# A change to a kernel

A Trainium2 kernel in raw Bass. Each change is traced through the code before it is run; then its result is given, and at the end why.

## The inputs

From the reference program:

~~~python
kernel_name = 'mk_gnn_preln_d2_gnn_r64_4d40ad'
~~~

The reference program's inputs, by name, type and shape:

~~~text
x: float32 [100000, 64]
src: int32 [25000]
dst: int32 [25000]
edge_attr_8: float32 [25000, 8]
L0_gnn_Wq: float32 [64, 64]
L0_gnn_Wk: float32 [64, 64]
L0_gnn_Wv: float32 [64, 64]
L1_gnn_W1l: float32 [64, 128]
L1_gnn_b1: float32 [128]
L1_gnn_W1r: float32 [64, 128]
L1_gnn_W2l: float32 [128, 64]
L1_gnn_b2: float32 [64]
L1_gnn_W2r: float32 [128, 64]
~~~

## The kernel

This version passes the check below. Parts that the changes do not touch are left out, as marked.

~~~python
import concourse.bass as bass
from concourse import mybir
from contextlib import ExitStack
import math
N, E, D, HEADS, HID = 100000, 25000, 64, 4, 128
HD = D // HEADS
P = 128
COLS = -(-E // P)
TILES = 4
ROUNDS = COLS // TILES
W = D + HEADS
PAD_KEY = N + TILES * P
WHOLE = P - 16
TABLE = -(-(PAD_KEY + 1) // (ROUNDS * P // 4)) * (ROUNDS * P // 4)
EPS = 1e-5
ROWS = 16
CHUNK = P * ROWS
FULL = N // CHUNK
TAIL = (N - FULL * CHUNK) // ROWS
TAIL_WHOLE = TAIL // 16 * 16
PAST = (FULL + 1) * CHUNK
NB = 4
LEAD = 3
EARLY = range(NB, 2 * NB + 1)
LATE = 3 * NB
THIN, BARE = 4, 2
RING = 2 * NB
LEADS = [3 + e // 16 for e in range(ROUNDS)]
ZW = TABLE * W // (ROUNDS * P)
ZA = TABLE * D // (ROUNDS * P)
assert COLS == ROUNDS * TILES and FULL + 1 == ROUNDS and FULL * CHUNK + TAIL * ROWS == N and (FULL + 1) * CHUNK <= TABLE
assert TABLE * W % (ROUNDS * P) == 0 == TABLE * D % (ROUNDS * P)
LO = 256
HI = (N - 1) // LO + 1
HIST_TILES = 10
HIST_ROUNDS = -(-COLS // HIST_TILES)
FIND_TILES = 7
FIND_FROM = HIST_ROUNDS + 1
FINDS = COLS // FIND_TILES
assert FINDS * FIND_TILES == COLS and FIND_FROM + FINDS <= ROUNDS
R8 = 8
UNITS = 2 * (FULL + 1)
DIRECT = 24
PLACES = 14
KEPT = ROUNDS - 1 + PLACES
LAST = UNITS - DIRECT - KEPT
NX = 12
V_ROWS = R8 - 3
X_AHEAD = 6
AHEAD = 26
ALIKE, MORE = 6, 16
EDGE_AT = [DIRECT - 2 + e + max(e - ALIKE, 0) * MORE // (ROUNDS - 1 - ALIKE) for e in range(ROUNDS)]
assert DIRECT % 2 == KEPT % 2 == LAST % 2 == NX % 2 == PLACES % 2 == 0 and LAST <= NX and len(set(EDGE_AT)) == ROUNDS
def pieces(j):
    return j * (j + 1) // 2 * P
def gnn_kernel(nc, x, src, dst, Wq, Wk, Wv, W1l, b1, W1r, W2l, b2, W2r, out):
    fp32, bf16, i32 = mybir.dt.float32, mybir.dt.bfloat16, mybir.dt.int32
    ALU, ACT, AX = mybir.AluOpType, mybir.ActivationFunctionType, mybir.AxisListType
    V, A, T = nc.vector, nc.scalar, nc.tensor
    ctx = ExitStack()
    with ctx:
        def sb(name, shape, dt=fp32):
            return ctx.enter_context(nc.sbuf_tensor(name, shape, dt))
        def pb(name, shape, dt=fp32):
            return ctx.enter_context(nc.psum_tensor(name, shape, dt))
        def sem(name):
            return ctx.enter_context(nc.semaphore(name))
        def two(make, name, *shape):
            return [make(f"{name}{n}", *shape) for n in range(2)]
        def ring(make, name, *shape):
            return [make(f"{name}{n}", *shape) for n in range(NB)]
        att_sums = nc.dram_tensor("att_sums", [TABLE, W], fp32).ap()
        agg_sums = nc.dram_tensor("agg_sums", [TABLE, D], fp32).ap()
        x1_dram = nc.dram_tensor("x1_dram", [TABLE, D], fp32).ap()
        key_dram = nc.dram_tensor("key_dram", [2 * COLS, P], fp32).ap()
        lo_dram = nc.dram_tensor("lo_dram", [COLS, P], bf16).ap()
# ... lines 77 to 79 left out
        def place(*shape):
            nonlocal taken
            n = math.prod(shape)
            taken += n
            assert taken <= PLACES * R8 * D
            names = "abc"[:len(shape)]
            return places[:, taken - n:taken].rearrange(f"p ({' '.join(names)}) -> p {' '.join(names)}", **dict(zip(names, shape))) \
                if len(shape) > 1 else places[:, taken - n:taken]
# ... lines 88 to 148 left out
        keyT = free[:, at:at + 4 * P].rearrange("p (a w) -> p a w", a=4)
# ... lines 150 to 166 left out
        mean2 = sb("mean2", [P, ROWS])
        diff = sb("diff", [P, ROWS])
        ssq = sb("ssq", [P, ROWS])
        ssq2 = sb("ssq2", [P, ROWS])
        logv = sb("logv", [P, ROWS])
        rstd = sb("rstd", [P, ROWS])
        shift = sb("shift", [P, R8])
        both_r = two(sb, "both_r", [P, TILES])
        half_r = two(sb, "half_r", [P, TILES])
        weight = sb("weight", [P, TILES, HEADS])
        x_pair = [t[:].rearrange("p (j e d) -> p j e d", e=2, d=D) for t in got]
        att_got = [t[:, 0:TILES * W].rearrange("p (t w) -> p t w", w=W) for t in got]
        catT = two(sb, "catT", [P, 4 * P])
        gT = two(sb, "gT", [P, 4 * P])
        h_mid, h_pair = (t[:].rearrange("p (j e d) -> p j e d", e=2, d=D) for t in gT)
        x_mid = [t[:, :, 0, :] for t in (h_mid, h_pair)]
        hT = catT[0]
        att = sb("att", [P, TILES, HEADS])
        att_c = sb("att_c", [P, TILES, HEADS])
        z_inv = sb("z_inv", [P, TILES, HEADS])
        parts = sb("parts", [P, 3, TILES * D])
        h_e = [parts[:, n].rearrange("p (t d) -> p t d", d=D) for n in range(2)]
        upper = parts[:].rearrange("p k c -> p (k c)").bitcast(bf16).rearrange("p (k c two) -> p k c two", k=3, two=2)[:, :, :, 1]
        upper_of = upper.rearrange("p k (t d) -> p t k d", d=D)
        zn = sb("zn", [P, ROWS, HEADS])
        area = sb("area", [P, (NX + 2 * NB) * R8 * D])
        assert NB * ROWS * (D + W) <= (NX + 2 * NB) * R8 * D
        xb = [area[:, n * ROWS * D:(n + 1) * ROWS * D].rearrange("p (r d) -> p r d", d=D) for n in range(NB)]
        tb = [area[:, NB * ROWS * D + n * ROWS * W:NB * ROWS * D + (n + 1) * ROWS * W].rearrange("p (r w) -> p r w", w=W) for n in range(NB)]
        HALF = R8 * D
        xa = [area[:, n * HALF:(n + 1) * HALF].rearrange("p (r d) -> p r d", d=D) for n in range(NX)]
        cat = [area[:, (NX + 2 * n) * HALF:(NX + 2 * n + 2) * HALF].rearrange("p (r e d) -> p r e d", e=2, d=D) for n in range(NB)]
        bank = pb("bank", [P, 8, 512])
        HT, SUMS = bank[:, 1, :], [bank[:, 4, :], bank[:, 5, :]]
        QKV = bank[:, 2:4, 0:6 * D].rearrange("p a (t w) -> p a t w", t=2)
        HIST, KEYS_T = bank[:, 6:8, :], bank[:, 6, :]
        CATT, G = bank[:, 0:2, :], [bank[:, 2, :], bank[:, 3, :]]
        UPTO, N_ATT, E_ATT = bank[:, 0, :], bank[:, 2:4, :].rearrange("p a (r d) -> p (a r) d", d=D), bank[:, 6, 0:TILES * D].rearrange("p (t d) -> p t d", d=D)
        MSG, Y = bank[:, 4, 0:TILES * D], [bank[:, 6, :], bank[:, 7, :]]
        AT = (0, 3, 1, 2)
        PARTS = bank[:, 4:6, :].rearrange("p a w -> p (a w)")[:, TILES * D:]
        s_w, s_keys = sem("weights_in"), sem("edges_in")
        s_fill, s_mask, s_ones = sem("filled"), sem("masks_made"), sem("constants_set")
        s_plain, s_upto = sem("masks_filled"), sem("upto_in_psum")
        s_z0, s_z1, s_out = sem("att_sums_zeroed"), sem("agg_sums_zeroed"), sem("out_begun")
        x_rows_ready = sem("x_rows_ready")
        s_b2, s_b2all = sem("b2_ready"), sem("b2_repeated")
        v_step, a_step = sem("vector_step"), sem("scalar_step")
        parts_ready, partsT, partsT_copied, parts_out = sem("parts_ready"), sem("partsT_done"), sem("partsT_copied"), sem("parts_stored")
        low_ready, high_ready, hist_done = sem("low_ready"), sem("high_ready"), sem("hist_done")
        hist_copied, hist_split = sem("hist_copied"), sem("hist_split")
        lo_row_in = two(sem, "lo_row_in")
        lowT_ready, find_done, found_read = sem("lowT_ready"), sem("find_done"), sem("found_read")
        key_flat, key_rows_out = sem("keys_flat"), sem("key_rows_stored")
        key_row_in = two(sem, "key_row_in")
        same_done, sum_done = sem("same_done"), sem("sum_done")
        sums_ready, row_ready = sem("sums_ready"), sem("sum_row_ready")
        scattered, round_begun = sem("scattered"), sem("round_begun")
        waits_met = sem("waits_met")
        got_early = [sem(f"got_x_early{n}") for n in range(len(EARLY))]
        got_x, got_att, got_agg = ring(sem, "got_x"), ring(sem, "got_att"), two(sem, "got_agg")
        agg_here = sem("agg_batches_here")
        mean_ready, ssq_ready, rstd_ready = sem("mean_ready"), sem("ssq_ready"), sem("rstd_ready")
        h_ready, hT_done, hT_copied = sem("h_ready"), sem("hT_done"), sem("hT_copied")
        qkv_done, q_copied, att_ready, exp_ready = sem("qkv_done"), sem("q_copied"), sem("att_ready"), sem("exp_ready")
        vals_ready, kept_x, kept_h = sem("vals_ready"), sem("kept_x"), sem("kept_h")
        xm_ready, he_ready = sem("x_centred"), sem("h_edge_ready")
        loaded = [sem(f"chunk_loaded{n}") for n in range(NB)]
        stored = [sem(f"chunk_stored{n}") for n in range(NB)]
        x1_ready = sem("x1_ready")
        x1_in = [sem(f"x1_in{n}") for n in range(NX)]
        agg_in = ring(sem, "agg_in")
        direct_out = [sem(f"direct_stored{n}") for n in range(NX)]
        shift_ready, rest_ready, cat_ready, y_read, msg_ready = sem("shift_ready"), sem("rest_of_cat_ready"), sem("cat_ready"), sem("y_read"), sem("messages_ready")
        catT_done, catT_copied, g_done, g_ready, w2_done = sem("catT_done"), sem("catT_copied"), sem("g_done"), sem("g_ready"), sem("w2_done")
        kept_out = sem("kept_added")
        last_out = [sem(f"last_added{n}") for n in range(NX // 2)]
        def chunk_of(t):
            return t[0:FULL * CHUNK, :].rearrange("(c p r) w -> c p (r w)", p=P, r=ROWS), \
                t[FULL * CHUNK:N, :].rearrange("(p r) w -> p (r w)", r=ROWS)
        def all_chunks_of(t):
            return t[0:(FULL + 1) * CHUNK, :].rearrange("(c p r) w -> c p (r w)", p=P, r=ROWS)
        def unit_of(t, u):
            return all_chunks_of(t)[u // 2][:, u % 2 * R8 * D:(u % 2 + 1) * R8 * D]
        def kept_at(t, n):
            if t < PLACES:
                return places[:, t * R8 * D:(t + n) * R8 * D]
            return big[:, (t - PLACES) * R8 * D:(t - PLACES + n) * R8 * D]
        def bcast(col, inner):
            return col.unsqueeze(len(col.shape)).broadcast_to([*col.shape, inner])
        def pair_of(i):
            if i in EARLY:
                return x_early[i - NB], got_early[i - NB], 128
            elsewhere = len([e for e in EARLY if e < i and e % NB == i % NB])
            return x_pair[i % NB], got_x[i % NB], (i // NB + 1 - elsewhere) * 128
        def hist_tiles(i):
            return range(HIST_TILES * i, min(HIST_TILES * (i + 1), COLS))
        def node_group(s, q):
            return 2 * s + len([a for a in EDGE_AT if a < s]) + q
        def edge_group(e):
            return 2 * (EDGE_AT[e] + 1) + e
        def edge_behind(s):
            return EDGE_AT.index(s) if s in EDGE_AT else None
        def key_row_of(b):
            flat = key_dram.rearrange("c p -> (c p)")[b * TILES * P:(b + 1) * TILES * P]
            return flat.rearrange("(a n) -> a n", a=1).broadcast_to([P, TILES * P])
        ALL = UNITS
        SAGE, OUT = ROUNDS, 2 * ROUNDS
        block = ctx.enter_context(nc.Block())
        @block.sync
        def _(sp):
            last = E - (P - 1) * COLS
            flat = src_key[:].rearrange("p a b -> p (a b)")
            sp.wait_ge(s_fill, 1)
            for a, z in ((0, WHOLE), (WHOLE, P - 1)):
                sp.dma_start(flat[a:z, :], src[a * COLS:z * COLS].rearrange("(p c) -> p c", c=COLS)).then_inc(s_keys, 16)
            sp.dma_start(flat[P - 1:P, 0:last], src[(P - 1) * COLS:E].rearrange("(p c) -> p c", p=1)).then_inc(s_keys, 16)
            sp.wait_ge(s_fill, 3)
            for to, of in ((wqkv[0:D, 0:D], Wq), (wqkv[D:P, D:2 * D], Wk), (wqkv[D:P, 2 * D:3 * D], Wv),
                           (w1[0:D, :], W1l), (w1[D:P, :], W1r), (w2l[:, :], W2l), (w2r[:, :], W2r),
                           (b1c[:, :], b1.rearrange("(p a) -> p a", a=1)),
                           (b2f[:, :], b2.rearrange("(a n) -> a n", a=1).broadcast_to([3, D])),
                           (b2w, b2.rearrange("(a n) -> a n", a=1).broadcast_to([P, D]))):
                sp.dma_start(to, of).then_inc(s_w, 16)
            sp.wait_ge(s_fill, 4)
            att_flat, agg_flat = (t.rearrange("n w -> (n w)").rearrange("(c p f) -> c p f", c=ROUNDS, p=P)
                                  for t in (att_sums, agg_sums))
            with sp.Fori(0, ROUNDS) as c:
                sp.dma_start(att_flat[c], zeros).then_inc(s_z0, 16)
            sp.wait_ge(partsT_copied, 2)
            sp.dma_start(lo_dram[0:P, :], loT[:, 0, :]).then_inc(parts_out, 16)
            sp.dma_start(lo_dram[P:COLS, :], loT[2 * P - COLS:P, 1, :]).then_inc(parts_out, 16)
            def load_lo_row(r):
                if r == 0:
                    sp.wait_ge(hist_done, HIST_ROUNDS)
                    sp.wait_ge(parts_out, 32)
                if r >= 2:
                    sp.wait_ge(lowT_ready, r - 1)
                w = FIND_TILES * P
                row = lo_dram.rearrange("c p -> (c p)")[r * w:(r + 1) * w].rearrange("(a n) -> a n", a=1)
                sp.dma_start(lo_row[r % 2], row.broadcast_to([P, w])).then_inc(lo_row_in[r % 2], 16)
            sp.dma_start(out[PAST:TABLE, :].rearrange("(p r) w -> p (r w)", r=ROWS - 2), zeros[0:(TABLE - PAST) // (ROWS - 2), 0:(ROWS - 2) * D]).then_inc(s_out, 16)
            sp.wait_ge(s_b2all, 1)
            begun = DIRECT
            for c in range(ROUNDS):
                sp.wait_ge(h_ready, min(c, ROUNDS - LEAD) + 1)
                sp.dma_start(agg_flat[c], zeros[:, 0:ZA]).then_inc(s_z1, 16)
                if 0 <= c - FIND_FROM + 1 < FINDS:
                    load_lo_row(c - FIND_FROM + 1)
                for u in range(begun, DIRECT + (UNITS - DIRECT) * (c + 1) // ROUNDS):
                    sp.dma_start(unit_of(out, u), b2all).then_inc(s_out, 16)
                    begun = u + 1
            assert begun == UNITS
            x_chunks, x_t = chunk_of(x)
            att_chunks, x1_chunks = all_chunks_of(att_sums), all_chunks_of(x1_dram)
            def flat(tile):
                return tile.rearrange("p r w -> p (r w)")
            def load_x(c):
                if c == 0:
                    for a, z in ((0, TAIL_WHOLE), (TAIL_WHOLE, TAIL)):
                        sp.dma_start(flat(xb[0][a:z]), x_t[a:z, :]).then_inc(loaded[0], 16)
                else:
                    sp.dma_start(flat(xb[c % NB]), x_chunks[c - 1]).then_inc(loaded[c % NB], 16)
            def load_sums(c):
                sp.dma_start(flat(tb[c % NB]), att_chunks[c - 1 if c else FULL]).then_inc(loaded[c % NB], 16)
            sp.wait_ge(s_ones, 4)
            for c in range(NB - 1):
                load_x(c)
            sp.wait_ge(scattered, 64 * SAGE)
            for c in range(NB - 1):
                load_sums(c)
            for c in range(ROUNDS):
                if c + NB - 1 < ROUNDS:
                    if c:
                        sp.wait_ge(stored[(c - 1) % NB], ((c - 1) // NB + 1) * 16)
                    load_x(c + NB - 1)
                    load_sums(c + NB - 1)
                sp.wait_ge(x1_ready, c + 1)
                sp.dma_start(x1_chunks[c - 1 if c else FULL], flat(xb[c % NB])).then_inc(stored[c % NB], 16)
            for n in range(NB):
                sp.wait_ge(stored[n], 16 * len(range(n, ROUNDS, NB)))
            def load_x1(s):
                if s >= NX:
                    if s - NX < DIRECT:
                        sp.wait_ge(direct_out[s % NX], 16 * (s // NX))
                    else:
                        sp.wait_ge(y_read, s - NX + 1)
                sp.dma_start(xa[s % NX].rearrange("p r d -> p (r d)"), unit_of(x1_dram, s)).then_inc(x1_in[s % NX], 16)
            def load_agg(s):
                if s >= NB:
                    sp.wait_ge(catT_done, node_group(s - NB, 1) + 1)
                sp.dma_start(cat[s % NB][:, :, 0, :], unit_of(agg_sums, s).rearrange("p (r d) -> p r d", d=D)).then_inc(agg_in[s % NB], 16)
            def load_key_row(i):
                b = OUT + i
                sp.wait_ge(same_done, b - 1)
                sp.dma_start(key_row[b % 2][:], key_row_of(SAGE + i)).then_inc(key_row_in[b % 2], 16)
            def store_direct(s):
                sp.wait_ge(y_read, s + 1)
                sp.dma_start(unit_of(out, s), xa[s % NX].rearrange("p r d -> p (r d)")).then_inc(direct_out[s % NX], 16)
# ... lines 366 to 386 left out
            for n in range(NX // 2):
                sp.wait_ge(last_out[n], 16 * len([s for s in range(DIRECT + KEPT, ALL) if s % NX == 2 * n]))
            sp.wait_ge(s_out, 16 * (UNITS + 1 - DIRECT))
        @block.gpsimd
        def _(pool):
            G_ = nc.gpsimd
            G_.memset(src_key[:], PAD_KEY).then_inc(s_fill, 1)
            G_.memset(dst_key[:], PAD_KEY).then_inc(s_fill, 1)
            G_.memset(wqkv[:], 0.0).then_inc(s_fill, 1)
            G_.memset(zeros, 0.0).then_inc(s_fill, 1)
# ... lines 397 to 407 left out
            def after_waits():
                pool.sem_inc(waits_met, 1)
            def gather(to, table, row, s):
                pool.indirect_dma_start(out=to, out_offset=None, in_=table,
                                        in_offset=bass.IndirectOffsetOnAxis(ap=row, axis=0)).then_inc(s, 16)
            def scatter(b, table, row_of, values, begun=waits_met):
                pool.wait_ge(sums_ready, b + 1)
                if b < OUT:
                    pool.wait_ge(row_ready, b + 1)
                if b:
                    pool.wait_ge(scattered, 64 * b)
                pool.sem_inc(begun, 1)
                for j in range(TILES):
                    pool.indirect_dma_start(out=table, out_offset=bass.IndirectOffsetOnAxis(ap=row_of(j), axis=0),
                                            in_=values[:, j, :], in_offset=None, compute_op=ALU.add).then_inc(scattered, 16)
            def scatter_att(i):
                scatter(i, att_sums, lambda j: sum_row[i % NB][:, j:j + 1], sums[i % NB][:].rearrange("p (t w) -> p t w", w=W))
            def scatter_agg(i):
                scatter(SAGE + i, agg_sums, lambda j: dst_row[:, i, j:j + 1],
                        sums[(SAGE + i) % NB][:, 0:TILES * D].rearrange("p (t d) -> p t d", d=D))
            def scatter_out(i):
                scatter(OUT + i, out, lambda n: dst_row[:, i, AT[n]:AT[n] + 1],
                        lead[i % RING].rearrange("p (t d) -> p t d", d=D), round_begun)
            def gather_x(i, those=range(2 * TILES)):
                to, landed, _ = pair_of(i)
                for n in those:
                    j, end = n // 2, n % 2
                    c = end * TILES + j
                    gather(to[:, j, end, :], x, x_rows[:, i, c:c + 1], landed)
# ... lines 437 to 445 left out
            for i in range(EARLY.stop + 1, LATE + 1):
                for those in (range(0, 3), range(3, 6), range(6, 8)):
# ... lines 448 to 450 left out
                    done += 1
            assert done == LATE + 1 - LEAD
            for i in range(LATE + 1, ROUNDS):
                pool.wait_ge(h_ready, i - NB + 1)
                pool.wait_ge(kept_x, i - NB + 1)
                after_waits()
                gather_x(i)
                scatter_att(i - LEAD)
            for i in range(ROUNDS - LEAD, ROUNDS):
                scatter_att(i)
            pool.wait_ge(scattered, 64 * SAGE)
            pool.wait_ge(s_z1, 16 * ROUNDS)
            def gather_att(i, those=range(TILES)):
                if i >= NB and 0 in those:
                    pool.wait_ge(he_ready, i - NB + 1)
                after_waits()
                for j in those:
                    gather(att_got[i % NB][:, j, :], att_sums, src_key[:, i, j:j + 1], got_att[i % NB])
            for i in range(ROUNDS - THIN):
                gather_att(i)
                if i >= NB:
                    scatter_agg(i - NB)
            late = [(i, a) for i in range(ROUNDS - THIN, ROUNDS) for a in range(2)]
            for r in range(THIN + NB):
                for i, a in late[len(late) * r // (THIN + NB - BARE):len(late) * (r + 1) // (THIN + NB - BARE)]:
                    gather_att(i, range(2 * a, 2 * a + 2))
                scatter_agg(ROUNDS - THIN - NB + r)
            def gather_agg(b, j):
                gather(cat_e[:, b, j, 0, :], agg_sums, src_key[:, b, j:j + 1], got_agg[b % 2])
            def agg_batch_here(b):
                pool.wait_ge(got_agg[b % 2], 64 * (b // 2 + 1))
                pool.sem_inc(agg_here, 1)
            pool.wait_ge(scattered, 64 * OUT)
            for b in range(AHEAD):
                for j in range(TILES):
# ... lines 486 to 488 left out
            for n in range(NX):
                pool.wait_ge(direct_out[n], 16 * len(range(n, DIRECT, NX)))
            pool.wait_ge(s_out, 16 * (UNITS + 1 - DIRECT))
            for i in range(ROUNDS):
                b = AHEAD + i // 2
                if i % 2 and b - 1 < ROUNDS:
                    agg_batch_here(b - 1)
                scatter_out(i)
                if b < ROUNDS:
                    for j in (0, 1) if i % 2 == 0 else (2, 3):
                        gather_agg(b, j)
            out16 = out.rearrange("(n r) w -> n (r w)", r=ROWS)
            def add(c, of, s):
                pool.indirect_dma_start(out=out16, out_offset=bass.IndirectOffsetOnAxis(ap=chunk_row[:, c:c + 1], axis=0),
                                        in_=of, in_offset=None, compute_op=ALU.add).then_inc(s, 16)
            pool.wait_ge(s_mask, 6)
            pool.wait_ge(scattered, 64 * (OUT + ROUNDS))
# ... lines 506 to 518 left out
        def _(dve):
            steps = 0
            def mark(ins):
                nonlocal steps
                ins.then_inc(v_step, 1)
                steps += 1
                return steps
            def link(ins):
                dve.wait_ge(v_step, mark(ins))
            V.memset(eps[:], EPS).then_inc(s_ones, 1)
            V.memset(ones3[:], 1.0).then_inc(s_ones, 1)
            V.memset(xb[0], 0.0).then_inc(s_ones, 1)
            V.memset(tb[0], 0.0).then_inc(s_ones, 1)
            dve.wait_ge(s_keys, 96)
            dve.wait_ge(s_mask, 6)
            for n, key in enumerate((src_key, dst_key)):
                one = slice(n * TILES, (n + 1) * TILES)
                half = keys_f[:, n * ROUNDS:(n + 1) * ROUNDS]
                V.tensor_scalar(x_rows[:, 0:ROUNDS, one], key[:], float(N - 1), None, ALU.min).then_inc(x_rows_ready, 1)
                V.tensor_copy(half[:, :, 0:TILES], key[:])
                link(V.tensor_tensor(half[:, :, TILES:], spare[:], key[:], ALU.subtract))
            V.tensor_copy(UPTO, upto[:]).then_inc(s_upto, 1)
            V.tensor_copy(cnt_inv[:], src_key[:])
            V.tensor_copy(cnt_sq[:], dst_key[:]).then_inc(key_flat, 1)
            flat_key = dst_key[:].rearrange("p a b -> p (a b)")
            link(V.tensor_scalar(part_i[:], flat_key, LO - 1, None, ALU.bitwise_and))
            link(V.tensor_copy(lo_f[:], part_i[:]))
            link(V.tensor_scalar(part_i[:], flat_key, 8, None, ALU.logical_shift_right))
            V.tensor_copy(lane[:], lane_i[:])
            V.tensor_copy(count_f, count_i)
            link(V.tensor_copy(hi_f[:], part_i[:]))
            V.tensor_scalar(hi_half[:], hi_f[:], 0.5, None, ALU.add).then_inc(parts_ready, 1)
            dve.wait_ge(s_w, 16 * 10)
            V.tensor_copy(b2all.rearrange("p (r d) -> p r d", d=D), b2w.unsqueeze(1).broadcast_to([P, R8, D])).then_inc(s_b2all, 1)
            link(V.tensor_copy(b2part[:, 0, :], b2f[:]))
            link(V.tensor_tensor(b2rest[:, 0, :], b2f[:], b2part[:, 0, :], ALU.subtract))
            link(V.tensor_copy(b2part[:, 1, :], b2rest[:, 0, :]))
            link(V.tensor_tensor(b2rest[:, 1, :], b2rest[:, 0, :], b2part[:, 1, :], ALU.subtract))
            link(V.tensor_copy(b2part[:, 2, :], b2rest[:, 1, :]))
            link(V.tensor_scalar(b2sel[:], b2part[:, 0, :], ident[0:3, 0:1], None, ALU.mult))
            for n in (1, 2):
                link(V.scalar_tensor_tensor(out=b2sel[:], in0=b2part[:, n, :], scalar=ident[0:3, n:n + 1], in1=b2sel[:],
                                            op0=ALU.mult, op1=ALU.add))
            V.tensor_copy(b2rows[:], b2sel[:].unsqueeze(1).broadcast_to([3, R8, D])).then_inc(s_b2, 1)
            def compare(b):
                dve.wait_ge(key_row_in[b % 2], 16 * (b // 2 + 1))
                dve.wait_ge(s_upto, 1)
                if b >= 2:
                    dve.wait_ge(sum_done, b - 1)
                for j in range(TILES):
                    w = (j + 1) * P
                    ins = V.scalar_tensor_tensor(out=same[b % 2][:, pieces(j):pieces(j + 1)], in0=key_row[b % 2][:, 0:w],
                                                 scalar=keys_f[:, b, j:j + 1], in1=UPTO[:, (TILES - 1 - j) * P:],
                                                 op0=ALU.is_equal, op1=ALU.mult, accum_out=count[:, j:j + 1])
                ins.then_inc(same_done, 1)
            def target(b):
                dve.wait_ge(same_done, b + 1)
                if SAGE > b >= NB:
                    dve.wait_ge(scattered, 64 * (b - NB + 1))
                key = keys_f[:, b, :]
                link(V.scalar_tensor_tensor(out=pushed[:], in0=count[:], scalar=1.0, in1=key[:, TILES:], op0=ALU.is_gt, op1=ALU.mult))
                to = sum_row[b % NB][:] if b < SAGE else dst_row[:, b - SAGE, :]
                V.tensor_tensor(to, pushed[:], key[:, 0:TILES], ALU.add).then_inc(row_ready, 1)
            def deviations(of, n, negative=False):
                for r in range(n):
# ... lines 584 to 586 left out
                if negative:
                    V.scalar_tensor_tensor(out=mean2[:, 0:n], in0=even[:, :, 1], scalar=-1.0, in1=odd[:, :, 1],
                                           op0=ALU.mult, op1=ALU.subtract).then_inc(mean_ready, 1)
                else:
                    V.tensor_tensor(mean2[:, 0:n], even[:, :, 1], odd[:, :, 1], ALU.add)
                landed = mark(V.tensor_tensor(diff[:, 0:n], even[:, :, 1], odd[:, :, 1], ALU.subtract))
# ... lines 593 to 595 left out
            def statistics(of, n, negative=False):
                deviations(of, n, negative)
                V.tensor_tensor(ssq[:, 0:n], ssq2[:, 0:n], diff[:, 0:n], ALU.add).then_inc(ssq_ready, 1)
            def centre(of, to, n):
                return V.scalar_tensor_tensor(out=to, in0=bcast(mean2[:, 0:n], D), scalar=-0.5, in1=of, op0=ALU.mult, op1=ALU.add)
            def scaled(of, to, n):
                return V.scalar_tensor_tensor(out=to, in0=of, scalar=0.0, in1=bcast(rstd[:, 0:n], D), op0=ALU.max, op1=ALU.mult)
            def by_head(t):
                return t.rearrange("p t (h d) -> p t h d", h=HEADS)
            def scores(i):
                dve.wait_ge(qkv_done, i + 1)
                dve.wait_ge(q_copied, i + 1)
                link(V.tensor_tensor(qk[:].rearrange("p (a t) d -> p a t d", a=2), QKV[:, :, :, D:2 * D],
                                     q_sb[:].rearrange("p (a t) d -> p a t d", a=2), ALU.mult))
                link(V.reduce_sum(att[:], by_head(qk[:]), axis=AX.X))
                link(V.tensor_tensor(att[:], att[:], bcast(both_r[i % 2][:], HEADS), ALU.mult))
                V.tensor_scalar(att_c[:], att[:], 10.0, -10.0, ALU.min, ALU.max).then_inc(att_ready, 1)
            def weighted(i):
                dve.wait_ge(exp_ready, i + 1)
                link(V.tensor_tensor(weight[:], vals[i % 2][:, :, D:W], bcast(half_r[i % 2][:], HEADS), ALU.mult))
                for a in range(2):
                    tiles = slice(2 * a, 2 * a + 2)
                    ins = V.tensor_tensor(by_head(vals[i % 2][:, tiles, 0:D]), by_head(QKV[:, a, :, 2 * D:3 * D]),
                                          bcast(weight[:, tiles, :], HD), ALU.mult)
                ins.then_inc(vals_ready, 1)
            def low_bytes(i):
                if i >= 2:
                    dve.wait_ge(hist_done, i - 1)
                for t, c in enumerate(hist_tiles(i)):
                    ins = V.tensor_scalar(low[i % 2][:, t, :], count_f[:, 0:LO], lo_f[:, c:c + 1], None, ALU.is_equal)
                ins.then_inc(low_ready, 1)
            def split_hist():
                dve.wait_ge(hist_copied, 1)
                link(V.tensor_tensor(hist_d, hist_f[:, :, 0:HI], hist_f[:, :, 1:HI + 1], ALU.subtract))
                link(V.tensor_copy(hist_hi, hist_d))
                V.tensor_tensor(hist_lo, hist_d, hist_hi, ALU.subtract).then_inc(hist_split, 1)
            def transposed_low(r):
                dve.wait_ge(lo_row_in[r % 2], 16 * (r // 2 + 1))
                if r >= 2:
                    dve.wait_ge(find_done, FIND_TILES * (r - 1))
                for h in range(2):
                    ins = V.tensor_scalar(lowT[r % 2][:, h, :], lo_row[r % 2], lane[:, h:h + 1], None, ALU.is_equal)
                ins.then_inc(lowT_ready, 1)
            def find(r, those):
                if not 0 <= r < FINDS:
                    return
                for c in (FIND_TILES * r + t for t in those):
                    dve.wait_ge(find_done, c + 1)
                    if c >= 2:
                        dve.wait_ge(found_read, c - 1)
                    V.scalar_tensor_tensor(out=found[c % 2], in0=count_f[:, 0:HI], scalar=hi_f[:, c:c + 1],
                                           in1=HIST[:, c % 2, 0:HI], op0=ALU.is_equal, op1=ALU.mult,
                                           accum_out=cnt[:].rearrange("p i t -> p (i t)")[:, c:c + 1]).then_inc(found_read, 1)
            for i in range(ROUNDS):
# ... lines 650 to 660 left out
                ends = rstd[:, 0:2 * TILES].rearrange("p (j e) -> p j e", e=2)
                V.scalar_tensor_tensor(out=both_r[i % 2][:], in0=ends[:, :, 0], scalar=0.25, in1=ends[:, :, 1], op0=ALU.mult, op1=ALU.mult)
                V.tensor_scalar(half_r[i % 2][:], ends[:, :, 1], 0.5, None, ALU.mult)
                if i:
                    weighted(i - 1)
                target(i)
                if i < HIST_ROUNDS:
                    low_bytes(i)
                if i == HIST_ROUNDS:
                    split_hist()
                if 0 <= i - FIND_FROM + 1 < FINDS:
                    transposed_low(i - FIND_FROM + 1)
            scores(ROUNDS - 1)
            weighted(ROUNDS - 1)
            dve.wait_ge(found_read, COLS)
            link(V.tensor_scalar(cnt[:], cnt[:], 1.0, None, ALU.max))
            V.tensor_tensor(cnt_sq[:], cnt[:], cnt[:], ALU.mult)
            link(V.reciprocal(cnt_inv[:], cnt[:]))
            dve.wait_ge(kept_x, ROUNDS)
            for i in range(ROUNDS):
                n, b = i % NB, SAGE + i
                sums_e, sums_n = att_got[n], tb[n]
                dve.wait_ge(got_att[n], (i // NB + 1) * 64)
                e_sum = mark(V.tensor_scalar(z_inv[:], sums_e[:, :, D:W], 1e-8, None, ALU.add))
                dve.wait_ge(loaded[n], (i // NB + 1) * 32 + (16 if n == 0 else 0))
                n_sum = mark(V.tensor_scalar(zn[:], sums_n[:, :, D:W], 1e-8, None, ALU.add))
                dve.wait_ge(v_step, e_sum)
                e_inv = mark(V.reciprocal(z_inv[:], z_inv[:]))
                dve.wait_ge(v_step, n_sum)
                n_inv = mark(V.reciprocal(zn[:], zn[:]))
                dve.wait_ge(v_step, e_inv)
                e_mul = mark(V.tensor_tensor(by_head(E_ATT), by_head(sums_e[:, :, 0:D]), bcast(z_inv[:], HD), ALU.mult))
                dve.wait_ge(v_step, n_inv)
                n_mul = mark(V.tensor_tensor(by_head(N_ATT), by_head(sums_n[:, :, 0:D]), bcast(zn[:], HD), ALU.mult))
                dve.wait_ge(v_step, e_mul)
                e_add = mark(V.tensor_tensor(x1_e[:], E_ATT, edge[:, i], ALU.add))
                dve.wait_ge(v_step, n_mul)
                V.tensor_tensor(xb[n], xb[n], N_ATT, ALU.add).then_inc(x1_ready, 1)
                dve.wait_ge(v_step, e_add)
                dve.wait_ge(rstd_ready, b)
                deviations(x1_e[:], TILES)
                link(V.scalar_tensor_tensor(out=ssq[:, 0:TILES], in0=ssq2[:, 0:TILES], scalar=D * EPS, in1=diff[:, 0:TILES], op0=ALU.add, op1=ALU.add))
                V.tensor_tensor(ssq[:, TILES:2 * TILES], ssq[:, 0:TILES], cnt_sq[:, i, :], ALU.mult).then_inc(ssq_ready, 1)
                if i >= 2:
                    dve.wait_ge(kept_h, i - 1)
                centre(x1_e[:], x_mid[i % 2], TILES).then_inc(xm_ready, 1)
                compare(b)
                target(b)
            def node_statistics(s):
                dve.wait_ge(x1_in[s % NX], 16 * (s // NX + 1))
                dve.wait_ge(rstd_ready, OUT + s)
                statistics(xa[s % NX], R8, True)
            def node_norm(s):
# ... lines 714 to 716 left out
                V.scalar_tensor_tensor(out=shift[:], in0=mean2[:, 0:R8], scalar=0.5, in1=rstd[:, 0:R8],
                                       op0=ALU.mult, op1=ALU.mult).then_inc(shift_ready, 1)
                dve.wait_ge(shift_ready, s + 1)
                if s >= NB:
# ... lines 721 to 724 left out
            def output(s):
                dve.wait_ge(w2_done, node_group(s, 1) + 1)
                own = xa[s % NX]
                to = kept_at(s - DIRECT, 1).rearrange("p (r d) -> p r d", d=D) if DIRECT <= s < DIRECT + KEPT else own
                V.tensor_tensor(to, own, Y[s % 2].rearrange("p (r d) -> p r d", d=D), ALU.add).then_inc(y_read, 1)
            def equal(i):
                b = OUT + i
                dve.wait_ge(key_row_in[b % 2], 16 * (b // 2 + 1))
                dve.wait_ge(sum_done, b - 1)
                for j in range(TILES):
                    ins = V.tensor_scalar(same16[b % 2][:, pieces(j):pieces(j + 1)], key_row[b % 2][:, 0:(j + 1) * P],
                                          keys_f[:, SAGE + i, j:j + 1], None, ALU.is_equal)
                ins.then_inc(same_done, 1)
            def message(i):
                dve.wait_ge(w2_done, edge_group(i) + 1)
                if i:
                    dve.wait_ge(sum_done, OUT + i)
                link(V.tensor_tensor(parts[:, 0].rearrange("p (t d) -> p t d", d=D), MSG.rearrange("p (t d) -> p t d", d=D),
                                     bcast(cnt_inv[:, i, :], D), ALU.mult))
                link(V.tensor_tensor(parts[:, 1], parts[:, 0], upper[:, 0], ALU.subtract))
                V.tensor_tensor(parts[:, 2], parts[:, 1], upper[:, 1], ALU.subtract).then_inc(msg_ready, 1)
            def total(i):
                b = OUT + i
                dve.wait_ge(sum_done, b + 1)
                dve.wait_ge(scattered, 64 * (OUT + max(i - RING + 1, 0)))
                V.reduce_sum(lead[i % RING].rearrange("p (t d) -> p t d", d=D),
                             PARTS.rearrange("p (t k d) -> p t d k", k=3, d=D), axis=AX.X).then_inc(sums_ready, 1)
# ... lines 752 to 775 left out
        def _(act):
            steps = 0
            def load_key_row(b):
                if b >= 2:
                    act.wait_ge(same_done, b - 1)
                A.dma_start(key_row[b % 2][:], key_row_of(b)).then_inc(key_row_in[b % 2], 16)
            def rsqrt(n, r, bias):
                nonlocal steps
                act.wait_ge(ssq_ready, r + 1)
                A.activation(logv[:, 0:n], ssq[:, 0:n], ACT.Ln, bias=bias, scale=1.0 / D).then_inc(a_step, 1)
                steps += 1
                act.wait_ge(a_step, steps)
                A.activation(rstd[:, 0:n], logv[:, 0:n], ACT.Exp, scale=-0.5).then_inc(rstd_ready, 1)
            def copy_sums(b, of, width):
                act.wait_ge(sum_done, b + 1)
                if b >= NB:
                    act.wait_ge(scattered, 64 * (b - NB + 1))
                A.copy(sums[b % NB][:, 0:TILES * width], of[:, 0:TILES * width]).then_inc(sums_ready, 1)
# ... lines 794 to 796 left out
            for a, z in ((0, WHOLE), (WHOLE, P - 1)):
                A.dma_start(flat[a:z, :], dst[a * COLS:z * COLS].rearrange("(p c) -> p c", c=COLS)).then_inc(s_keys, 16)
            A.dma_start(flat[P - 1:P, 0:last], dst[(P - 1) * COLS:E].rearrange("(p c) -> p c", p=1)).then_inc(s_keys, 16)
            A.preload_act_table_set("natural_log_exp_and_others")
            act.wait_ge(s_ones, 4)
            act.wait_ge(s_w, 16 * 10)
            act.wait_ge(partsT, 1)
            A.copy(keyT, KEYS_T.rearrange("p (a w) -> p a w", a=4)).then_inc(a_step, 1)
            steps += 1
            act.wait_ge(a_step, steps)
            for n in range(2):
                A.dma_start(key_dram[n * COLS:n * COLS + P, :], keyT[:, 2 * n, :]).then_inc(key_rows_out, 16)
                A.dma_start(key_dram[n * COLS + P:(n + 1) * COLS, :], keyT[2 * P - COLS:P, 2 * n + 1, :]).then_inc(key_rows_out, 16)
            A.copy(loT, HIST[:, 1, 0:2 * P].rearrange("p (a w) -> p a w", a=2)).then_inc(partsT_copied, 2)
            act.wait_ge(key_rows_out, 64)
            load_key_row(0)
            load_key_row(1)
            def q_and_exp(i):
                act.wait_ge(qkv_done, i + 1)
                if i:
                    act.wait_ge(att_ready, i)
                A.copy(q_sb[:].rearrange("p (a t) d -> p a t d", a=2), QKV[:, :, :, 0:D]).then_inc(q_copied, 1)
                act.wait_ge(att_ready, i + 1)
                if i >= 2:
                    act.wait_ge(sum_done, i - 1)
                A.activation(vals[i % 2][:, :, D:W], att_c[:], ACT.Exp).then_inc(exp_ready, 1)
            def high_steps(i):
                if i >= 2:
                    act.wait_ge(hist_done, i - 1)
                for t, c in enumerate(hist_tiles(i)):
                    ins = A.activation(high[i % 2][:, t, :], count_f, ACT.Sign, bias=hi_half[:, c:c + 1], scale=-1.0)
                ins.then_inc(high_ready, 1)
# ... lines 829 to 854 left out
            for i in range(ROUNDS):
# ... lines 856 to 861 left out
                for j in range(TILES):
                    ins = A.activation(h_e[i % 2][:, j, :], x_mid[i % 2][:, j, :], ACT.Relu, scale=rstd[:, TILES + j:TILES + j + 1])
                ins.then_inc(he_ready, 1)
                if i + 2 < ROUNDS:
                    load_key_row(b + 2)
# ... lines 867 to 870 left out
            def hidden(g):
                act.wait_ge(g_done, g + 1)
                if g >= 2:
                    act.wait_ge(w2_done, g - 1)
                A.activation(gT[g % 2][:], G[g % 2], ACT.Relu, bias=b1c[:, 0:1]).then_inc(g_ready, 1)
            def group(g):
                act.wait_ge(catT_done, g + 1)
                if g >= 2:
                    act.wait_ge(g_done, g - 1)
                A.activation(catT[g % 2][:], CATT[:, g % 2, :], ACT.Relu).then_inc(catT_copied, 1)
                if g:
                    hidden(g - 1)
            def node_rest(s):
                act.wait_ge(shift_ready, s + 1)
                if s >= NB:
                    act.wait_ge(catT_done, node_group(s - NB, 1) + 1)
                for r in range(V_ROWS, R8):
                    ins = A.activation(cat[s % NB][:, r, 1, :], xa[s % NX][:, r, :], ACT.Relu, bias=shift[:, r:r + 1], scale=rstd[:, r:r + 1])
                ins.then_inc(rest_ready, 1)
            def node_rsqrt(s):
                rsqrt(R8, OUT + s, eps[:, 0:1])
# ... lines 892 to 894 left out
            for s in range(ALL):
# ... lines 896 to 899 left out
                e = edge_behind(s)
                if e is not None:
                    group(edge_group(e))
                if s + 2 < ALL:
# ... lines 904 to 906 left out
        def _(pe):
            def sum_up(b, to, values, width):
                pe.wait_ge(same_done, b + 1)
                for i in range(TILES):
                    for j in range(i, TILES):
                        ins = T.matmul(to[:, i * width:(i + 1) * width], same[b % 2][:, pieces(j) + i * P:pieces(j) + (i + 1) * P],
                                       values[:, j, :], start=(j == i), stop=(j == TILES - 1))
                ins.then_inc(sum_done, 1)
            pe.wait_ge(s_mask, 6)
            pe.wait_ge(s_ones, 4)
            pe.wait_ge(s_w, 16 * 10)
            pe.wait_ge(key_flat, 1)
            for n, first in enumerate((0, COLS - P)):
                for m, keys in enumerate((cnt_inv, cnt_sq)):
                    T.transpose(KEYS_T[:, (2 * m + n) * P:(2 * m + n + 1) * P], keys[:].rearrange("p i t -> p (i t)")[:, first:first + P], ident[:])
            pe.wait_ge(parts_ready, 1)
            for n, first in enumerate((0, COLS - P)):
                ins = T.transpose(HIST[:, 1, n * P:(n + 1) * P], lo_f[:, first:first + P], ident[:])
            ins.then_inc(partsT, 1)
            pe.wait_ge(partsT_copied, 2)
            def sum_attention(i):
                pe.wait_ge(vals_ready, i + 1)
                if i >= 2:
                    pe.wait_ge(sums_ready, i - 1)
                sum_up(i, SUMS[i % 2], vals[i % 2], W)
            def build_hist(i):
                pe.wait_ge(low_ready, i + 1)
                pe.wait_ge(high_ready, i + 1)
                for t, c in enumerate(hist_tiles(i)):
                    for h in range(2):
                        ins = T.matmul(HIST[:, h, 0:HI + 1], low[i % 2][:, t, h * P:(h + 1) * P], high[i % 2][:, t, :],
                                       start=(c == 0), stop=(c == COLS - 1))
                ins.then_inc(hist_done, 1)
            def find(r):
                pe.wait_ge(lowT_ready, r + 1)
                if r == 0:
# ... lines 943 to 970 left out
            for i in range(ROUNDS):
                b = SAGE + i
                pe.wait_ge(he_ready, i + 1)
                pe.wait_ge(sums_ready, b - 1)
                sum_up(b, SUMS[b % 2], h_e[i % 2], D)
            pe.wait_ge(sums_ready, OUT)
            pe.wait_ge(found_read, COLS)
            pe.wait_ge(s_b2, 1)
            def transposes(g, of):
                if g >= 2:
                    pe.wait_ge(catT_copied, g - 1)
                for t in range(4):
                    ins = T.transpose(CATT[:, g % 2, t * P:(t + 1) * P], of(t), ident[:])
                ins.then_inc(catT_done, 1)
            def node_transposes(s, q):
                if q == 0:
                    pe.wait_ge(cat_ready, s + 1)
                    pe.wait_ge(agg_in[s % NB], 16 * (s // NB + 1))
                if q == V_ROWS // TILES:
                    pe.wait_ge(rest_ready, s + 1)
                transposes(node_group(s, q), lambda t: cat[s % NB][:, 4 * q + t].rearrange("p e d -> p (e d)"))
            def edge_transposes(i):
                pe.wait_ge(agg_here, i + 1)
                pe.wait_ge(kept_h, i + 1)
                transposes(edge_group(i), lambda t: cat_e[:, i, t].rearrange("p e d -> p (e d)"))
            def times_w1(g):
                pe.wait_ge(catT_copied, g + 1)
                if g >= 2:
                    pe.wait_ge(g_ready, g - 1)
                T.matmul(G[g % 2], w1[:], catT[g % 2][:], start=True, stop=True).then_inc(g_done, 1)
# ... lines 1001 to 1014 left out
            def edge_w2(i):
                g = edge_group(i)
                pe.wait_ge(g_ready, g + 1)
                if i:
                    pe.wait_ge(sums_ready, OUT + i)
                for t in range(TILES):
                    ins = T.matmul(MSG[:, t * D:(t + 1) * D], gT[g % 2][:, t * P:(t + 1) * P], w2l[:], start=True, stop=True)
                ins.then_inc(w2_done, 1)
# ... lines 1023 to 1033 left out
            def second_layer(g):
                for s in range(ALL):
                    if g in (node_group(s, 0), node_group(s, 1)):
                        return node_w2(s, g - node_group(s, 0))
                edge_w2(next(e for e in range(ROUNDS) if edge_group(e) == g))
            def layers_behind(g):
                if g >= 1:
                    times_w1(g - 1)
                if g >= 2:
                    second_layer(g - 2)
# ... lines 1044 to 1057 left out
_INS = ["x", "src", "dst", "L0_gnn_Wq", "L0_gnn_Wk", "L0_gnn_Wv", "L1_gnn_W1l", "L1_gnn_b1", "L1_gnn_W1r",
        "L1_gnn_W2l", "L1_gnn_b2", "L1_gnn_W2r"]
def kernel(**inputs):
# ... lines 1061 to 1065 left out
    for name in _INS:
        a = np.ascontiguousarray(inputs[name])
        arrays[f"in_{name}"] = a
        args.append(nc.dram_tensor(f"in_{name}", a.shape, mybir.dt.from_np(a.dtype), kind="ExternalInput").ap())
    out = nc.dram_tensor("out", (TABLE, D), mybir.dt.float32, kind="ExternalOutput").ap()
# ... lines 1071 to 1074 left out
~~~

## The check

Each version is built for the chip and then run in the instruction-level simulator with its race detector on. The run must end, and the outputs must be finite and agree with the reference within bounds. A version can fail by a data race, a semaphore race, a deadlock, NaN or inf, wrong values, a read of memory that it has not written, or a refusal by the build. The simulator fills memory that was never written with NaN and refuses most reads of bytes that still belong to an earlier tile.

## Change 1, to the kernel above

~~~diff
--- before.py
+++ after.py
@@ -25,6 +25,9 @@
 LATE = 3 * NB
 THIN, BARE = 4, 2
 RING = 2 * NB
+ATT_RATE = 8
+ATT_BY_SP = [-(-P * (t + 1) // ATT_RATE) + 3 for t in range((ROUNDS - THIN - 4) * ATT_RATE // P)]
+assert NB <= ATT_BY_SP[0] and ATT_BY_SP[-1] < ROUNDS - THIN and all(P * (t + 2) // ATT_RATE >= i for t, i in enumerate(ATT_BY_SP))
 LEADS = [3 + e // 16 for e in range(ROUNDS)]
 ZW = TABLE * W // (ROUNDS * P)
 ZA = TABLE * D // (ROUNDS * P)
@@ -193,6 +196,10 @@
         assert NB * ROWS * (D + W) <= (NX + 2 * NB) * R8 * D
         xb = [area[:, n * ROWS * D:(n + 1) * ROWS * D].rearrange("p (r d) -> p r d", d=D) for n in range(NB)]
         tb = [area[:, NB * ROWS * D + n * ROWS * W:NB * ROWS * D + (n + 1) * ROWS * W].rearrange("p (r w) -> p r w", w=W) for n in range(NB)]
+        past = area[:, NB * ROWS * (D + W):]
+        x_tile = [past[:, n * D:(n + 1) * D] for n in range(3)]
+        att_tile = [past[:, (3 + n) * D + n * HEADS:(4 + n) * D + (n + 1) * HEADS] for n in range(2)]
+        in_rows = past[:, 6 * D:6 * D + 4 * P].bitcast(i32).rearrange("p (m a w) -> p m a w", m=2, a=2)
         HALF = R8 * D
         xa = [area[:, n * HALF:(n + 1) * HALF].rearrange("p (r d) -> p r d", d=D) for n in range(NX)]
         cat = [area[:, (NX + 2 * n) * HALF:(NX + 2 * n + 2) * HALF].rearrange("p (r e d) -> p r e d", e=2, d=D) for n in range(NB)]
@@ -210,6 +217,7 @@
         s_plain, s_upto = sem("masks_filled"), sem("upto_in_psum")
         s_z0, s_z1, s_out = sem("att_sums_zeroed"), sem("agg_sums_zeroed"), sem("out_begun")
         x_rows_ready = sem("x_rows_ready")
+        in_rows_ready = sem("tile_rows_ready")
         s_b2, s_b2all = sem("b2_ready"), sem("b2_repeated")
         v_step, a_step = sem("vector_step"), sem("scalar_step")
         parts_ready, partsT, partsT_copied, parts_out = sem("parts_ready"), sem("partsT_done"), sem("partsT_copied"), sem("parts_stored")
@@ -223,6 +231,7 @@
         sums_ready, row_ready = sem("sums_ready"), sem("sum_row_ready")
         scattered, round_begun = sem("scattered"), sem("round_begun")
         waits_met = sem("waits_met")
+        got_att_tile = two(sem, "got_att_tile")
         got_early = [sem(f"got_x_early{n}") for n in range(len(EARLY))]
         got_x, got_att, got_agg = ring(sem, "got_x"), ring(sem, "got_att"), two(sem, "got_agg")
         agg_here = sem("agg_batches_here")
@@ -259,6 +268,20 @@
                 return x_early[i - NB], got_early[i - NB], 128
             elsewhere = len([e for e in EARLY if e < i and e % NB == i % NB])
             return x_pair[i % NB], got_x[i % NB], (i // NB + 1 - elsewhere) * 128
+        def rows_of_tile(m, c, a, z):
+            return in_rows[c:c + 1, m, 0, a:z] if c < P else in_rows[c - COLS + P:c - COLS + P + 1, m, 1, a:z]
+        def some_rows(sp, m, c, table, to, a, z, s):
+            for r in range(a, z, 4):
+                _, rows = nc.values_load_multi_w_load_instructions(
+                    rows_of_tile(m, c, r, r + 4), engines=(mybir.EngineType.SP,), min_val=0, max_val=PAD_KEY,
+                    skip_runtime_bounds_check_because="each index lies in the table: the DMA checks it too")
+                for p, row in enumerate(rows, r):
+                    sp.dma_start(to[p:p + 1, :], table[bass.ds(row, 1), :]).then_inc(s, 16)
+        def att_runs(i):
+            if i not in ATT_BY_SP:
+                return [(slice(0, TILES), att_got[i % NB])]
+            return [(slice(0, TILES - 1), att_got[i % NB][:, 0:TILES - 1, :]),
+                    (slice(TILES - 1, TILES), att_tile[ATT_BY_SP.index(i) % 2].rearrange("p (t w) -> p t w", t=1))]
         def hist_tiles(i):
             return range(HIST_TILES * i, min(HIST_TILES * (i + 1), COLS))
         def node_group(s, q):
@@ -330,6 +353,7 @@
             def load_sums(c):
                 sp.dma_start(flat(tb[c % NB]), att_chunks[c - 1 if c else FULL]).then_inc(loaded[c % NB], 16)
             sp.wait_ge(s_ones, 4)
+            sp.wait_ge(in_rows_ready, 2)
             for c in range(NB - 1):
                 load_x(c)
             sp.wait_ge(scattered, 64 * SAGE)
@@ -341,6 +365,12 @@
                         sp.wait_ge(stored[(c - 1) % NB], ((c - 1) // NB + 1) * 16)
                     load_x(c + NB - 1)
                     load_sums(c + NB - 1)
+                for t, i in enumerate(ATT_BY_SP):
+                    a, z = max(ATT_RATE * c - P * t, 0), min(ATT_RATE * (c + 1) - P * t, P)
+                    if a < z:
+                        if a == 0 and t >= 2:
+                            sp.wait_ge(he_ready, ATT_BY_SP[t - 2] + 1)
+                        some_rows(sp, 0, i * TILES + TILES - 1, att_sums, att_tile[t % 2], a, z, got_att_tile[t % 2])
                 sp.wait_ge(x1_ready, c + 1)
                 sp.dma_start(x1_chunks[c - 1 if c else FULL], flat(xb[c % NB])).then_inc(stored[c % NB], 16)
             for n in range(NB):
@@ -467,7 +497,7 @@
                 for j in those:
                     gather(att_got[i % NB][:, j, :], att_sums, src_key[:, i, j:j + 1], got_att[i % NB])
             for i in range(ROUNDS - THIN):
-                gather_att(i)
+                gather_att(i, range(TILES - (i in ATT_BY_SP)))
                 if i >= NB:
                     scatter_agg(i - NB)
             late = [(i, a) for i in range(ROUNDS - THIN, ROUNDS) for a in range(2)]
@@ -548,6 +578,9 @@
             V.tensor_copy(count_f, count_i)
             link(V.tensor_copy(hi_f[:], part_i[:]))
             V.tensor_scalar(hi_half[:], hi_f[:], 0.5, None, ALU.add).then_inc(parts_ready, 1)
+            dve.wait_ge(partsT, 1)
+            V.tensor_copy(in_rows[:, 0], KEYS_T[:, 0:2 * P].rearrange("p (a w) -> p a w", a=2)).then_inc(in_rows_ready, 1)
+            V.tensor_scalar(in_rows[:, 1], KEYS_T[:, 2 * P:].rearrange("p (a w) -> p a w", a=2), float(N - 1), None, ALU.min).then_inc(in_rows_ready, 1)
             dve.wait_ge(s_w, 16 * 10)
             V.tensor_copy(b2all.rearrange("p (r d) -> p r d", d=D), b2w.unsqueeze(1).broadcast_to([P, R8, D])).then_inc(s_b2all, 1)
             link(V.tensor_copy(b2part[:, 0, :], b2f[:]))
@@ -679,9 +712,12 @@
             dve.wait_ge(kept_x, ROUNDS)
             for i in range(ROUNDS):
                 n, b = i % NB, SAGE + i
-                sums_e, sums_n = att_got[n], tb[n]
-                dve.wait_ge(got_att[n], (i // NB + 1) * 64)
-                e_sum = mark(V.tensor_scalar(z_inv[:], sums_e[:, :, D:W], 1e-8, None, ALU.add))
+                sums_n = tb[n]
+                dve.wait_ge(got_att[n], (i // NB + 1) * 64 - 16 * len([e for e in ATT_BY_SP if e <= i and e % NB == n]))
+                if i in ATT_BY_SP:
+                    dve.wait_ge(got_att_tile[ATT_BY_SP.index(i) % 2], 16 * P * (ATT_BY_SP.index(i) // 2 + 1))
+                for run, sums_e in att_runs(i):
+                    e_sum = mark(V.tensor_scalar(z_inv[:, run], sums_e[:, :, D:W], 1e-8, None, ALU.add))
                 dve.wait_ge(loaded[n], (i // NB + 1) * 32 + (16 if n == 0 else 0))
                 n_sum = mark(V.tensor_scalar(zn[:], sums_n[:, :, D:W], 1e-8, None, ALU.add))
                 dve.wait_ge(v_step, e_sum)
@@ -689,7 +725,8 @@
                 dve.wait_ge(v_step, n_sum)
                 n_inv = mark(V.reciprocal(zn[:], zn[:]))
                 dve.wait_ge(v_step, e_inv)
-                e_mul = mark(V.tensor_tensor(by_head(E_ATT), by_head(sums_e[:, :, 0:D]), bcast(z_inv[:], HD), ALU.mult))
+                for run, sums_e in att_runs(i):
+                    e_mul = mark(V.tensor_tensor(by_head(E_ATT[:, run]), by_head(sums_e[:, :, 0:D]), bcast(z_inv[:, run], HD), ALU.mult))
                 dve.wait_ge(v_step, n_inv)
                 n_mul = mark(V.tensor_tensor(by_head(N_ATT), by_head(sums_n[:, :, 0:D]), bcast(zn[:], HD), ALU.mult))
                 dve.wait_ge(v_step, e_mul)
@@ -924,6 +961,7 @@
                 ins = T.transpose(HIST[:, 1, n * P:(n + 1) * P], lo_f[:, first:first + P], ident[:])
             ins.then_inc(partsT, 1)
             pe.wait_ge(partsT_copied, 2)
+            pe.wait_ge(in_rows_ready, 2)
             def sum_attention(i):
                 pe.wait_ge(vals_ready, i + 1)
                 if i >= 2:
~~~

### Trace

1. The hunks, in order.
 - Constants: `ATT_RATE = 8`, `ATT_BY_SP` and an assert.
 - Views `past`, `x_tile`, `att_tile`, `in_rows`, all inside `area`.
 - Semaphores `in_rows_ready` and `got_att_tile[2]`.
 - Helpers `rows_of_tile`, `some_rows`, `att_runs`.
 - SP: a wait on `in_rows_ready`, and eight single-row loads per chunk trip into `att_tile`.
 - Pool: `gather_att` fetches three tiles instead of four for the listed rounds.
 - DVE, early: a wait on `partsT`, then two reads of `KEYS_T` (bank 6) that write `in_rows`.
 - DVE, second phase: new wait counts, and the sum and multiply split into runs.
 - PE: a wait on `in_rows_ready` before the histogram.

2. Constants. COLS = 196, ROUNDS = 49, TABLE = 65 * 1568 = 101920. The range has (49-4-4)*8//128 = 2 entries: t=0 gives 16+3 = 19, t=1 gives 32+3 = 35. The assert needs 4 <= 19, 35 < 45, 32 >= 19 and 48 >= 35. All hold.

3. Do the new views fit and stay clear of live data? `area` has 20*512 = 10240 columns, and `xb` plus `tb` end at 4*16*132 = 8448. So `past` has 1792 columns. `att_tile` covers 192:260 and 260:328, each 68 wide; `in_rows` covers 384:896. In the third phase `cat[2]` starts at column 8192 and `cat[3]` at 9216, so they overlap these views. SP's `load_agg` follows its last `x1_ready` wait at 49, which is after DVE consumed round 35. SP's register reads end at c = 31, earlier in its own stream. This overlap is ordered.

4. Does `in_rows` hold the right indices? PE transposes src columns 0..127 into `KEYS_T[:, 0:128]` and columns 68..195 into 128:256. Round 19 needs c = 79: partition 79, a = 0. Round 35 needs c = 143: 143-196+128 = 75 with a = 1, so column 68+75 = 143. Free index p gives the key of partition p, the same as `src_key[:, i, 3:4]`. Padding 100512 is below 101920. The conversion to int32 is of exact integers, and all 128 partitions are written. SP reads after `sp.wait_ge(in_rows_ready, 2)`. Values are right.

5. Are the att rows final when SP reads them? `sp.wait_ge(scattered, 64 * SAGE)` stands before the chunk loop, so every att scatter has landed.

6. Row-load counts. Tile 0: trips c = 0..15 issue 8 rows each, 128 in all, so `got_att_tile[0]` ends at 2048. DVE waits 16*128*1 = 2048. Tile 1: trips 16..31, also 2048. Each semaphore carries one tile only, and only the full total is awaited. The `t >= 2` branch never runs. No intermediate count is used.

7. Gather counts. Both 19 and 35 fall on n = 3. Round 19: gathers 3, 7, 11, 15 give 256, plus 48 = 304; the wait is 320-16 = 304. Round 23: 304+64 = 368, and the wait is 384-16. Round 35: 9*64-32 = 544 = 7*64+2*48. They agree.

8. Can SP and DVE lock? Tile 0's last rows go out in trip 15, after SP has met `x1_ready` 15; DVE needs them at i = 19. Tile 1's last rows go out at trip 31, needed at 35. DVE is never asked for a round that depends on a withheld row. Early on, DVE waits for `partsT`, which PE gives after `s_mask`, `s_ones`, `s_w`, `key_flat` and `parts_ready`; DVE's share of these comes before its new wait. No cycle.

9. Run shapes. `att_runs(19)` gives [P,3,68] and [P,1,68]; `z_inv[:, run]` and `E_ATT[:, run]` match. The wait on the last `e_sum` counts both marks, and the same holds for `e_mul`. Together the runs cover all four tiles.

10. PSUM around the new early reads. DVE:
 `dve.wait_ge(partsT, 1)` then `V.tensor_copy(in_rows[:, 0], KEYS_T[:, 0:2 * P]...)` and the `tensor_scalar` over `KEYS_T[:, 2 * P:]`.
 ACT: `act.wait_ge(partsT, 1)` then `A.copy(keyT, KEYS_T...)`.
 Both read bank 6 over all 128 partitions. Does anything order the two? ACT's other printed waits are `s_ones` 4 and `s_w` 160, both already implied by `partsT`, since PE waited for them. DVE waits for nothing of ACT's here, neither `a_step` nor `partsT_copied`. ACT does not wait on `in_rows_ready`. The pair is unordered and released by the same increment. DVE's two reads cover 512 columns and so does ACT's one, so on the natural schedule they overlap in time.

11. Is a read against a read harmless? The Trainium skill's PSUM page says that no two of the three engines may access the same bank in one partition at once. It reports ScalarE read with VectorE read as raising the collision on every execute, with wrong data returned. Elsewhere the kernel keeps such accesses apart: `scores` waits for `q_copied` before reading QKV, and `edge_w2` waits for `sums_ready` although MSG and PARTS use disjoint columns of bank 4. The new read has no such wait. Before the change, ACT was the only printed reader of bank 6 here.

12. PE against the new reads: `pe.wait_ge(in_rows_ready, 2)` precedes `build_hist`, which writes banks 6 and 7. That side is closed.

13. Remaining place: `some_rows` makes 64 calls of four register loads on SP. How those registers are reclaimed is not visible in the printed lines, so it stays a small unknown. The loads' operands are [1,4] int32 in SBUF and each DMA moves [1,68] fp32 between matching dtypes, legal on SP.

14. Weighing. Indices, counts, aliasing and progress all close. The one fault is the unordered ACT and DVE access to PSUM bank 6 right after `partsT`, met early in the run. It is a bank conflict, with some doubt whether two reads are reported. The forecast is a PSUM bank conflict between these reads.

Verdict before the run: it fails with a data race (chance of passing: 44 in 100).

### Result

The version failed with a data race.

~~~text
PsumBankConflict: PSUM bank conflict (core 0): Activation READ(bank) and the earlier DVE READ(bank) both use PSUM bank 6, partitions 0-31, and nothing orders them: the earlier instruction is DVE instruction #22 and engine Activation is only synchronized with DVE instructions through #20.
Prior Instruction I-8151 : DVE TensorScalarPtr out=[dt.int32@area_set+9088:[[10240, 128], [1, 256]]] in=[dt.float32@bank_set+3328:[[4096, 128], [1, 256]], 99999] op0=AluOpType.min reverse0=False op1=AluOpType.bypass reverse1=False apply_transpose=False is_tensor_scalar_addr=False is_scalar_tensor_tensor=False is_tensor_tensor_scan=False negate_second_output=False  update:S[tile_rows_ready]++1
Current Instruction I-17282 : ACT TensorCopy wait:S[partsT_done]>=1 out=[dt.float32@big_set+9824:[[25088, 128], [1, 512]]] in=[dt.float32@bank_set+3072:[[4096, 128], [1, 512]]]  update:S[scalar_step]++1
~~~

## Trying a fix

Step 10 found this. DVE #22 is the `tensor_scalar` into `in_rows[:, 1]`; the Activation read is the `keyT` copy, synchronized with DVE only through #20. Because `in_rows_ready` reaches 2 only after both new DVE reads, ACT must wait there; PE already does.

~~~diff
--- before.py
+++ after.py
@@ -839,4 +839,5 @@
             act.wait_ge(s_w, 16 * 10)
             act.wait_ge(partsT, 1)
+            act.wait_ge(in_rows_ready, 2)
             A.copy(keyT, KEYS_T.rearrange("p (a w) -> p a w", a=4)).then_inc(a_step, 1)
             steps += 1
~~~

Both DVE reads of bank 6 now finish before ACT's copy begins, and PE still waits for both engines before the histogram. No cycle follows: DVE reaches these reads through `partsT`, which needs nothing from ACT behind the new wait. Counts and space stay unchanged. The remaining risk is a fault hidden by this early stop, chiefly the 256 row indices loaded into SP registers and the single-row loads. A pass is likely. Chance of passing: 80 in 100.

The patched version passed the check.

The run confirms that one wait on ACT clears the conflict, and that the SP register loads and single-row loads pass the check; the patched version was not run on a chip. The patch cures the fault and keeps the whole change. It gives up ACT's freedom to copy `keyT` before or beside the DVE reads. The wait could stand on the DVE side instead, on `partsT_copied` 2.

## Why change 1 failed

The Trainium skill's PSUM page decides it: two engines may not use one bank and quadrant at once, reads included. It reports the error on 20 of 20 executes of overlapping streams, mostly with wrong data. Before the change ACT's copy was the only printed reader of `KEYS_T`, and `partsT` and `partsT_copied` kept PE's writes away from it on both sides.

On a chip, harm comes where the reads overlap.

The trace in hindsight. Step 10 decided it, step 11 supplied the rule that reads count against reads, and the result settles the doubt left in step 14, whether the checker reports them. Recounted: 10240 - 8448 = 1792 columns; round 19 waits 304, round 23 368, round 35 544; each tile semaphore reaches 2048. Steps 8 and 10 rest partly on ACT lines left out before its first printed DMA. Step 13 left the SP register loads open; the patched version keeps them, so the build and simulator accept them. The aliasing and counts of steps 3 to 9 also stand in the patched version.

To carry over. When a change adds an engine's access to a PSUM bank, look for an order between it and each other engine's access to the same bank and quadrant, whichever semaphores release them, because on trn2 two reads collide too where they overlap in time.
